# Mamba scan phase: output projection's token tiles, PSUM bank assignment and the RMS statistic after the residual sum

A Trainium2 kernel in raw Bass, reviewed for correctness before it was run.

## The reference

~~~python
import numpy as np
import jax
import jax.numpy as jnp
def _softmax(x, axis=-1):
    return jax.nn.softmax(x, axis=axis)
def _gelu(x):
    return jax.nn.gelu(x, approximate=True)
def _silu(x):
    return jax.nn.silu(x)
def _sigmoid(x):
    return jax.nn.sigmoid(x)
def _layernorm(x, axis=-1, eps=1e-05):
    m = jnp.mean(x, axis=axis, keepdims=True)
    v = jnp.var(x, axis=axis, keepdims=True)
    return (x - m) / jnp.sqrt(v + eps)
def _scatter_add(tgt, idx, src, axis=0):
    return tgt.at[idx].add(src)
def _segment_sum(src, seg, n):
    return jax.ops.segment_sum(src, seg, n)
kernel_name = 'mk_perceiver_d1_seqx_r2_65d88d'
def setup_inputs(seed: int=0):
    np.random.seed(seed)
    _w = jnp.asarray
    def _rec_inputs():
        import jax
        import jax.numpy as jnp
        _rk = jax.random.key(seed)
        x = -0.0002928 + 1 * jax.random.normal(jax.random.fold_in(_rk, 1), (1, 512, 512), jnp.float32)
        _lenS = 512 - jax.random.randint(jax.random.fold_in(_rk, 7), (1,), 0, max(1, 512 // 4) + 1, jnp.int32)
        _lenS2 = 8192 - jax.random.randint(jax.random.fold_in(_rk, 8), (1,), 0, max(1, 8192 // 4) + 1, jnp.int32)
        _ctx_1024P = jax.random.normal(jax.random.fold_in(_rk, 11), (1, 16, 512), jnp.float32)
        _ctx_1024c = jax.random.dirichlet(jax.random.fold_in(_rk, 511), 0.3 * jnp.ones((16,), jnp.float32), (1, 8192))
        _ctx_1024t = jnp.einsum('bsk,bkd->bsd', _ctx_1024c, _ctx_1024P)
        _ctx_1024t = _ctx_1024t * jax.lax.rsqrt(jnp.mean(jnp.square(_ctx_1024t)) + 1e-12) * 0.953939
        ctx_1024 = -1.39393e-06 + 0.999914 * (_ctx_1024t + 0.3 * jax.random.normal(jax.random.fold_in(_rk, 611), (1, 8192, 512), jnp.float32))
        return (x, ctx_1024)
    x, ctx_1024 = _rec_inputs()
    def _L0_xattn_setup():
        import jax, jax.numpy as jnp
        import numpy as np
        EMB = 512
        DM = 64
        NH = 16
        key = jax.random.key(seed)
        ks = jax.random.split(key, 11)
        bs, slen = (2, 1024)
        s = 1.0 / np.sqrt(EMB)
        inp = {'Q': jax.random.normal(ks[0], (bs, slen, EMB), jnp.float32), 'K': jax.random.normal(ks[1], (bs, slen, EMB), jnp.float32), 'V': jax.random.normal(ks[2], (bs, slen, EMB), jnp.float32), 'Wq': jax.random.normal(ks[3], (EMB, DM * NH), jnp.float32) * s, 'bq': jnp.zeros((DM * NH,), jnp.float32), 'Wk': jax.random.normal(ks[4], (EMB, DM * NH), jnp.float32) * s, 'bk': jnp.zeros((DM * NH,), jnp.float32), 'Wv': jax.random.normal(ks[5], (EMB, DM * NH), jnp.float32) * s, 'bv': jnp.zeros((DM * NH,), jnp.float32), 'Wo': jax.random.normal(ks[6], (DM * NH, EMB), jnp.float32) * (1.0 / np.sqrt(DM * NH)), 'bo': jnp.zeros((EMB,), jnp.float32)}
        return inp
    _L0_xattn_all = _L0_xattn_setup()
    _L0_xattn_in = {k: v for k, v in _L0_xattn_all.items() if k in ('Wq', 'bq', 'Wk', 'bk', 'Wv', 'bv', 'Wo', 'bo')}
    del _L0_xattn_all
    def _L0_attn_setup():
        import jax, jax.numpy as jnp
        import numpy as np
        EPS = 1e-06
        D_MODEL = 512
        D_STATE = 16
        D_CONV = 4
        BATCH = 2
        SEQ = 1024
        D_INNER = 2 * D_MODEL
        DT_RANK = D_MODEL // 16
        D_FF = 4 * D_MODEL
        def rmsnorm(x, w):
            return x * w * jax.lax.rsqrt(jnp.mean(x * x, axis=-1, keepdims=True) + EPS)
        def _ssm(h, in_proj_w, conv_w, conv_b, x_proj_w, dt_proj_w, dt_proj_b, A_log, D, out_proj_w):
            d_inner, d_state = A_log.shape
            dt_rank = dt_proj_w.shape[1]
            d_conv = conv_w.shape[-1]
            bsz = h.shape[0]
            xz = jnp.einsum('bld,ed->ble', h, in_proj_w)
            xin, z = jnp.split(xz, 2, axis=-1)
            xc = jnp.swapaxes(xin, 1, 2)
            xc = jax.lax.conv_general_dilated(xc, conv_w, (1,), [(d_conv - 1, 0)], feature_group_count=d_inner)
            xin = jax.nn.silu(jnp.swapaxes(xc + conv_b[:, None], 1, 2))
            x_dbl = jnp.einsum('bld,ed->ble', xin, x_proj_w)
            dt, Bm, Cm = jnp.split(x_dbl, [dt_rank, dt_rank + d_state], axis=-1)
            delta = jax.nn.softplus(jnp.einsum('blr,dr->bld', dt, dt_proj_w) + dt_proj_b)
            A = -jnp.exp(A_log)
            def step(hstate, t):
                delta_t, B_t, C_t, x_t = t
                dA = jnp.exp(delta_t[..., None] * A)
                dBx = (delta_t * x_t)[..., None] * B_t[:, None, :]
                hstate = dA * hstate + dBx
                y = jnp.einsum('bdn,bn->bd', hstate, C_t)
                return (hstate, y)
            tm = lambda a: jnp.swapaxes(a, 0, 1)
            h0 = jnp.zeros((bsz, d_inner, d_state), h.dtype)
            _, ys = jax.lax.scan(step, h0, (tm(delta), tm(Bm), tm(Cm), tm(xin)))
            y = jnp.swapaxes(ys, 0, 1) + xin * D
            return jnp.einsum('bld,ed->ble', y * jax.nn.silu(z), out_proj_w)
        key = jax.random.key(seed)
        ks = jax.random.split(key, 12)
        s = lambda k, shape, scale=0.02: jax.random.normal(k, shape, jnp.float32) * scale
        A_log = jnp.log(jnp.broadcast_to(jnp.arange(1, D_STATE + 1, dtype=jnp.float32), (D_INNER, D_STATE)))
        return {'x': jax.random.normal(ks[0], (BATCH, SEQ, D_MODEL), jnp.float32), 'norm1_w': jnp.ones((D_MODEL,), jnp.float32), 'norm2_w': jnp.ones((D_MODEL,), jnp.float32), 'in_proj_w': s(ks[1], (2 * D_INNER, D_MODEL)), 'conv_w': s(ks[2], (D_INNER, 1, D_CONV), 0.2), 'conv_b': jnp.zeros((D_INNER,), jnp.float32), 'x_proj_w': s(ks[3], (DT_RANK + 2 * D_STATE, D_INNER)), 'dt_proj_w': s(ks[4], (D_INNER, DT_RANK), 0.1), 'dt_proj_b': jax.random.uniform(ks[5], (D_INNER,), jnp.float32, -4.0, -3.0), 'A_log': A_log, 'D': jnp.ones((D_INNER,), jnp.float32), 'out_proj_w': s(ks[6], (D_MODEL, D_INNER)), 'w1': s(ks[7], (D_FF, D_MODEL)), 'w3': s(ks[8], (D_FF, D_MODEL)), 'w2': s(ks[9], (D_MODEL, D_FF))}
    _L0_attn_all = _L0_attn_setup()
    _L0_attn_in = {k: v for k, v in _L0_attn_all.items() if k in ('norm1_w', 'norm2_w', 'in_proj_w', 'conv_w', 'conv_b', 'x_proj_w', 'dt_proj_w', 'dt_proj_b', 'A_log', 'D', 'out_proj_w', 'w1', 'w3', 'w2')}
    del _L0_attn_all
    def _L0_ffn_setup():
        import jax, jax.numpy as jnp
        import numpy as np
        D_MODEL = 512
        N_EXPERTS = 16
        TOP_K = 2
        EXPERT_DIM = 512
        SHARED_DIM = 1024
        B, T = (2, 512)
        key = jax.random.key(seed)
        ks = jax.random.split(key, 7)
        std = 0.02
        return {'x': jax.random.normal(ks[0], (B, T, D_MODEL), dtype=jnp.float32), 'router_w': jax.random.normal(ks[1], (N_EXPERTS, D_MODEL), dtype=jnp.float32) * std, 'gate_up_w': jax.random.normal(ks[2], (N_EXPERTS, D_MODEL, 2 * EXPERT_DIM), dtype=jnp.float32) * std, 'down_w': jax.random.normal(ks[3], (N_EXPERTS, EXPERT_DIM, D_MODEL), dtype=jnp.float32) * std, 'shared_gate_w': jax.random.normal(ks[4], (SHARED_DIM, D_MODEL), dtype=jnp.float32) * std, 'shared_up_w': jax.random.normal(ks[5], (SHARED_DIM, D_MODEL), dtype=jnp.float32) * std, 'shared_down_w': jax.random.normal(ks[6], (D_MODEL, SHARED_DIM), dtype=jnp.float32) * std}
    _L0_ffn_all = _L0_ffn_setup()
    _L0_ffn_in = {k: v for k, v in _L0_ffn_all.items() if k in ('router_w', 'gate_up_w', 'down_w', 'shared_gate_w', 'shared_up_w', 'shared_down_w')}
    del _L0_ffn_all
    return {'x': x, 'ctx_1024': ctx_1024, 'L0_xattn_Wq': _L0_xattn_in['Wq'], 'L0_xattn_bq': _L0_xattn_in['bq'], 'L0_xattn_Wk': _L0_xattn_in['Wk'], 'L0_xattn_bk': _L0_xattn_in['bk'], 'L0_xattn_Wv': _L0_xattn_in['Wv'], 'L0_xattn_bv': _L0_xattn_in['bv'], 'L0_xattn_Wo': _L0_xattn_in['Wo'], 'L0_xattn_bo': _L0_xattn_in['bo'], 'L0_attn_norm1_w': _L0_attn_in['norm1_w'], 'L0_attn_norm2_w': _L0_attn_in['norm2_w'], 'L0_attn_in_proj_w': _L0_attn_in['in_proj_w'], 'L0_attn_conv_w': _L0_attn_in['conv_w'], 'L0_attn_conv_b': _L0_attn_in['conv_b'], 'L0_attn_x_proj_w': _L0_attn_in['x_proj_w'], 'L0_attn_dt_proj_w': _L0_attn_in['dt_proj_w'], 'L0_attn_dt_proj_b': _L0_attn_in['dt_proj_b'], 'L0_attn_A_log': _L0_attn_in['A_log'], 'L0_attn_D': _L0_attn_in['D'], 'L0_attn_out_proj_w': _L0_attn_in['out_proj_w'], 'L0_attn_w1': _L0_attn_in['w1'], 'L0_attn_w3': _L0_attn_in['w3'], 'L0_attn_w2': _L0_attn_in['w2'], 'L0_ffn_router_w': _L0_ffn_in['router_w'], 'L0_ffn_gate_up_w': _L0_ffn_in['gate_up_w'], 'L0_ffn_down_w': _L0_ffn_in['down_w'], 'L0_ffn_shared_gate_w': _L0_ffn_in['shared_gate_w'], 'L0_ffn_shared_up_w': _L0_ffn_in['shared_up_w'], 'L0_ffn_shared_down_w': _L0_ffn_in['shared_down_w']}
def reference(x, ctx_1024, L0_xattn_Wq, L0_xattn_bq, L0_xattn_Wk, L0_xattn_bk, L0_xattn_Wv, L0_xattn_bv, L0_xattn_Wo, L0_xattn_bo, L0_attn_norm1_w, L0_attn_norm2_w, L0_attn_in_proj_w, L0_attn_conv_w, L0_attn_conv_b, L0_attn_x_proj_w, L0_attn_dt_proj_w, L0_attn_dt_proj_b, L0_attn_A_log, L0_attn_D, L0_attn_out_proj_w, L0_attn_w1, L0_attn_w3, L0_attn_w2, L0_ffn_router_w, L0_ffn_gate_up_w, L0_ffn_down_w, L0_ffn_shared_gate_w, L0_ffn_shared_up_w, L0_ffn_shared_down_w):
    import jax
    import jax.numpy as jnp
    def _L0_xattn_ref(Q, K, V, Wq, bq, Wk, bk, Wv, bv, Wo, bo):
        import jax, jax.numpy as jnp
        import numpy as np
        EMB = 512
        DM = 64
        NH = 16
        bs, q_len, _ = Q.shape
        kv_len = K.shape[1]
        scale = 1.0 / np.sqrt(DM)
        q = (scale * (Q @ Wq + bq)).reshape(bs, q_len, NH, DM)
        k = (K @ Wk + bk).reshape(bs, kv_len, NH, DM)
        v = (V @ Wv + bv).reshape(bs, kv_len, NH, DM)
        qk = jnp.einsum('nlhd,nshd->nhls', q, k)
        a = jax.nn.softmax(qk, axis=-1)
        o = jnp.einsum('nhls,nshd->nlhd', a, v).reshape(bs, q_len, NH * DM)
        return o @ Wo + bo
    def _L0_attn_ref(x, norm1_w, norm2_w, in_proj_w, conv_w, conv_b, x_proj_w, dt_proj_w, dt_proj_b, A_log, D, out_proj_w, w1, w3, w2):
        import jax, jax.numpy as jnp
        import numpy as np
        EPS = 1e-06
        D_MODEL = 512
        D_STATE = 16
        D_CONV = 4
        BATCH = 2
        SEQ = 1024
        D_INNER = 2 * D_MODEL
        DT_RANK = D_MODEL // 16
        D_FF = 4 * D_MODEL
        def rmsnorm(x, w):
            return x * w * jax.lax.rsqrt(jnp.mean(x * x, axis=-1, keepdims=True) + EPS)
        def _ssm(h, in_proj_w, conv_w, conv_b, x_proj_w, dt_proj_w, dt_proj_b, A_log, D, out_proj_w):
            d_inner, d_state = A_log.shape
            dt_rank = dt_proj_w.shape[1]
            d_conv = conv_w.shape[-1]
            bsz = h.shape[0]
            xz = jnp.einsum('bld,ed->ble', h, in_proj_w)
            xin, z = jnp.split(xz, 2, axis=-1)
            xc = jnp.swapaxes(xin, 1, 2)
            xc = jax.lax.conv_general_dilated(xc, conv_w, (1,), [(d_conv - 1, 0)], feature_group_count=d_inner)
            xin = jax.nn.silu(jnp.swapaxes(xc + conv_b[:, None], 1, 2))
            x_dbl = jnp.einsum('bld,ed->ble', xin, x_proj_w)
            dt, Bm, Cm = jnp.split(x_dbl, [dt_rank, dt_rank + d_state], axis=-1)
            delta = jax.nn.softplus(jnp.einsum('blr,dr->bld', dt, dt_proj_w) + dt_proj_b)
            A = -jnp.exp(A_log)
            def step(hstate, t):
                delta_t, B_t, C_t, x_t = t
                dA = jnp.exp(delta_t[..., None] * A)
                dBx = (delta_t * x_t)[..., None] * B_t[:, None, :]
                hstate = dA * hstate + dBx
                y = jnp.einsum('bdn,bn->bd', hstate, C_t)
                return (hstate, y)
            tm = lambda a: jnp.swapaxes(a, 0, 1)
            h0 = jnp.zeros((bsz, d_inner, d_state), h.dtype)
            _, ys = jax.lax.scan(step, h0, (tm(delta), tm(Bm), tm(Cm), tm(xin)))
            y = jnp.swapaxes(ys, 0, 1) + xin * D
            return jnp.einsum('bld,ed->ble', y * jax.nn.silu(z), out_proj_w)
        x = x + _ssm(rmsnorm(x, norm1_w), in_proj_w, conv_w, conv_b, x_proj_w, dt_proj_w, dt_proj_b, A_log, D, out_proj_w)
        h = rmsnorm(x, norm2_w)
        mlp = jnp.einsum('blf,df->bld', jax.nn.silu(jnp.einsum('bld,fd->blf', h, w1)) * jnp.einsum('bld,fd->blf', h, w3), w2)
        return x + mlp
    def _L0_ffn_ref(x, router_w, gate_up_w, down_w, shared_gate_w, shared_up_w, shared_down_w):
        import jax, jax.numpy as jnp
        import numpy as np
        D_MODEL = 512
        N_EXPERTS = 16
        TOP_K = 2
        EXPERT_DIM = 512
        SHARED_DIM = 1024
        B, T = (2, 512)
        Bb, Tt, C = x.shape
        N = Bb * Tt
        E = gate_up_w.shape[0]
        logits = jnp.einsum('btc,ec->bte', x, router_w)
        top_vals, top_idx = jax.lax.top_k(logits, TOP_K)
        gates = jax.nn.sigmoid(top_vals)
        xf = x.reshape(N, C)
        sel = top_idx.reshape(N, TOP_K)
        gw = gates.reshape(N, TOP_K)
        w_full = jnp.zeros((N, E), dtype=x.dtype).at[jnp.arange(N)[:, None], sel].add(gw)
        gu = jnp.einsum('nc,ech->neh', xf, gate_up_w)
        gate, up = jnp.split(gu, 2, axis=-1)
        h = jax.nn.silu(gate) * up
        out_all = jnp.einsum('neh,ehc->nec', h, down_w)
        moe = jnp.einsum('ne,nec->nc', w_full, out_all).reshape(Bb, Tt, C)
        sg = jnp.einsum('btc,sc->bts', x, shared_gate_w)
        su = jnp.einsum('btc,sc->bts', x, shared_up_w)
        shared = jnp.einsum('bts,cs->btc', jax.nn.silu(sg) * su, shared_down_w)
        return moe + shared
    x = x + _L0_xattn_ref(_layernorm(x, axis=-1), ctx_1024, ctx_1024, L0_xattn_Wq, L0_xattn_bq, L0_xattn_Wk, L0_xattn_bk, L0_xattn_Wv, L0_xattn_bv, L0_xattn_Wo, L0_xattn_bo)
    x = x + _L0_attn_ref(_layernorm(x, axis=-1), L0_attn_norm1_w, L0_attn_norm2_w, L0_attn_in_proj_w, L0_attn_conv_w, L0_attn_conv_b, L0_attn_x_proj_w, L0_attn_dt_proj_w, L0_attn_dt_proj_b, L0_attn_A_log, L0_attn_D, L0_attn_out_proj_w, L0_attn_w1, L0_attn_w3, L0_attn_w2)
    x = x + _L0_ffn_ref(_layernorm(x, axis=-1), L0_ffn_router_w, L0_ffn_gate_up_w, L0_ffn_down_w, L0_ffn_shared_gate_w, L0_ffn_shared_up_w, L0_ffn_shared_down_w)
    return x
_drawn_inputs = setup_inputs
def setup_inputs(seed=0):
    import zlib
    import numpy as np
    out = dict(_drawn_inputs(seed))
    spreads = {'L0_xattn_bq': (0.0, 0.1),
     'L0_xattn_bk': (0.0, 0.1),
     'L0_xattn_bv': (0.0, 0.1),
     'L0_xattn_bo': (0.0, 0.1),
     'L0_attn_norm1_w': (1.0, 0.2),
     'L0_attn_norm2_w': (1.0, 0.2),
     'L0_attn_conv_b': (0.0, 0.1),
     'L0_attn_D': (1.0, 0.2)}
    factors = {}
    for name, (base, spread) in spreads.items():
        noise = np.random.default_rng([zlib.crc32(name.encode()), seed]).standard_normal(out[name].shape)
        drawn = base * np.exp(spread * noise) if base else spread * noise
        out[name] = jnp.asarray(drawn.astype(out[name].dtype))
    for name, factor in factors.items():
        out[name] = (out[name] * factor).astype(out[name].dtype)
    return out
~~~

## The kernel before

This version passed the check below.

Parts that the change does not touch are left out, as marked.

~~~python
import math
import numpy as np
import concourse.bass as bass
from concourse import mybir
from contextlib import ExitStack
F32 = mybir.dt.float32
F16 = mybir.dt.float16
ALU = mybir.AluOpType
ACT = mybir.ActivationFunctionType
AX = mybir.AxisListType
P = 128
T = 512
D = 512
TT = T // P
DC = D // P
SA = 16.0
SW = 256.0
class Chain:
    def __init__(self, eng, sem):
        self.eng, self.sem, self.n = eng, sem, 0
    def inc(self, ins):
        self.n += 1
        return ins.then_inc(self.sem, 1)
    def wait(self):
        self.eng.wait_ge(self.sem, self.n)
    def done(self, ins):
        self.inc(ins)
        self.wait()
class Space:
    def __init__(self, nc, ctx, prefix):
# ... lines 31 to 36 left out
    def sb(self, name, shape, dt=F32):
        return self.ctx.enter_context(self.nc.sbuf_tensor(f"{self.prefix}_{name}", shape, dt))
    def ps(self, name, shape, dt=F32):
        return self.ctx.enter_context(self.nc.psum_tensor(f"{self.prefix}_{name}", shape, dt))
    def sem(self, name):
        self.sems.append(self.nc.alloc_semaphore(f"{self.prefix}_{name}"))
# ... lines 43 to 48 left out
NH = 16
DH = 64
S = 8192
CK = 512
NCK = S // CK
PAIRS = NH // 2
KT = S // P
WC = 2048
TW = 3
WT = TW * (NCK // 2 - 1)
def latent_queries(nc, keep, x, wq, bq, wk, wv, bk, ctxT, q_dram):
    with ExitStack() as ctx:
        m = Space(nc, ctx, "lq")
        N = NH * DH
# ... lines 63 to 113 left out
        def _(act):
            def split(n):
                w, cols = halves[n]
                act.wait_ge(w_in[n % 3], 16 * (n // 3 + 1))
                nc.scalar.activation(his[w][:, :, cols], wf[n % 3][:, :, :], ACT.Copy, scale=SW).then_inc(wh_ready, 1)
            act.wait_ge(var_ready, 1)
            nc.scalar.activation(rows.sd[:, :], rows.var[:, :], ACT.Sqrt).then_inc(sd_ready, 1)
            split(0)
            for c in range(DC):
# ... lines 123 to 186 left out
LOG_P_MAX = math.log(256.0)
ONE_K = 256.0
SCORE = 1.0 / (SA * SA * 8)
BURSTS = (18, 36, 54, 71, 88, 105, 122, 139, 156, 173, 190)
def context_keys_values(nc, keep, ctxT, kd, vd, m_dram, mrow, m_out, wpack, wsplit):
    with ExitStack() as ctx:
# ... lines 193 to 219 left out
        VT = 2 * (CK // P)
# ... lines 221 to 230 left out
        def _(sp):
# ... lines 232 to 234 left out
            def store_weights(i, e, more):
# ... lines 236 to 239 left out
                if more:
                    load_weights(i + 1, e)
            def chunk(g, par, i, tiles, more):
                if more or g in (0, NCK - 3):
                    sp.wait_ge(ch_ready, g + 1)
# ... lines 245 to 278 left out
        def _(pool):
            def chunk(g, par, uses, i, tiles):
                nxt = 1 - par
                for n in range(8):
# ... lines 283 to 293 left out
                    nc.gpsimd.tensor_tensor(vs[par][:, hs, kt, DH:2 * DH],
                                            vf[:, n % 4, :].rearrange("p (h d) -> p h d", d=DH),
                                            vs[par][:, hs, kt, 0:DH], ALU.subtract).then_inc(vl_ready, 1)
                    if after:
                        nc.gpsimd.tensor_tensor(cl[nxt][:, :, :], cf[nxt][:, :, :], ch[nxt][:, :, :],
# ... lines 299 to 305 left out
        def _(act):
            def chunk(g, par, uses, i, tiles):
                act.wait_ge(k_out[par], 64 * (uses + 1))
                act.wait_ge(v_out[par], 16 * (uses + 1))
# ... lines 310 to 347 left out
        def _(dve):
# ... lines 349 to 360 left out
            for e in range(TW):
                dve.sem_inc(t_out[e], 32)
            def maxima(g, tiles):
                for m in tiles:
                    if isinstance(g, int) and g == 0 and m < TT:
                        continue
                    dve.wait_ge(s1_ready, g * (PAIRS * TT * 2) + (m - TT + 1) * 2)
                    nc.vector.reduce_max(mx[:, bass.ds(g * (NH * TT) + 2 * (m - TT), 2)], s1[:, m % 3, :, :],
                                         AX.X).then_inc(s1_max, 1)
            def chunk(g, par, uses, i, tiles):
                for n in range(8):
                    for burst, at in enumerate(BURSTS):
# ... lines 373 to 388 left out
        def _(pe):
            def scores(g, par, tiles):
                for m in tiles:
                    if isinstance(g, int) and g == 0 and m < TT:
# ... lines 393 to 395 left out
                    for e in range(2):
                        rows = slice(e * DH, (e + 1) * DH)
                        nc.tensor.matmul(s1[:, m % 3, e, :], keep.qh[rows, j, t * P:(t + 1) * P],
                                         keys[rows, j, :], start=True, stop=True,
                                         tile_position=(rows.start, 0)).then_inc(s1_ready, 1)
            def scores_free(g, tiles):
                if isinstance(g, int) and g == 0 and tiles[-1] < TT:
                    return
                pe.wait_ge(kh_ready, PAIRS * g + tiles[-1] // TT)
                pe.wait_ge(s1_max, g * (PAIRS * TT) + tiles[0] - TT + 2)
            def chunk(g, par, uses, i, tiles):
                def units(at, bank, pairs, done):
                    for k in range(12):
# ... lines 409 to 435 left out
RING = 8
FULL = 4
SUMS_AT, SCALE_AT, HIGH_AT, LOW_AT, CUT = 8, 14, 16, 18, 20
EPS1, EPS2 = 1e-5, 1e-6
LAG = 1
HP = KT // 2
SP = 4
HS = HP // SP
NST = 3
NQ = 4
DVE_HI = (1, 3, 5, 7)
def act_highs(n):
    return n // 8 * (8 - len(DVE_HI)) + sum(k not in DVE_HI for k in range(n % 8))
def attention(nc, keep, x, q_dram, m_dram, m_out, kd, vd, sums, r_dram, bv, bo, n1w, wsplit, xs_dram):
    with ExitStack() as ctx:
# ... lines 451 to 486 left out
        QP = HP // NQ
        QK = S // NQ
        CONST_PAIRS = (0, 2, QP, 2 * QP, 3 * QP)
        def load_queries(eng, first, end, sem):
            src = q_dram.rearrange("s (h d) t -> s d h t", d=DH)
            for q, s, at in ((qh, 0, 0), (ql, 1, 0), (qh, 0, DH)):
                eng.dma_start(q[at:at + DH, first * T:end * T].rearrange("d (h t) -> d h t", t=T),
                              src[s][:, first:end, :]).then_inc(sem, 16)
        @block.sync
        def _(sp):
# ... lines 497 to 601 left out
        def _(act):
# ... lines 603 to 624 left out
            high(PAIRS - 1)
            act.wait_ge(var_ready, 1)
            nc.scalar.activation(both[1][:, :, :], both[0][:, :, :], ACT.Sqrt).then_inc(sd_ready, 1)
            for c in range(DC):
# ... lines 629 to 631 left out
        def _(dve):
# ... lines 633 to 682 left out
            for t in range(TT):
                own.inc(nc.vector.tensor_tensor(xs[:, t, :], xs[:, t, :], bob, ALU.add))
            own.wait()
            for t in range(TT):
                dve.wait_ge(y_ready, t + 1)
# ... lines 688 to 690 left out
                own.inc(nc.vector.bn_aggr(bn_mv[:, t, :], bn_st[:, t, :]))
            own.wait()
            var, sd, rs, tmp = both
            own.done(nc.vector.tensor_scalar(var[:, 0, :], bn_mv[:, :, 1], EPS1, None, ALU.add))
            nc.vector.scalar_tensor_tensor(var[:, 1, :], var[:, 0, :], EPS2, bn_mv[:, :, 1], ALU.mult,
                                           ALU.add).then_inc(var_ready, 1)
            dve.wait_ge(var_ready, 1)
            dve.wait_ge(sd_ready, 1)
            own.done(nc.vector.reciprocal(rs[:, :, :], sd[:, :, :]))
# ... lines 700 to 786 left out
class W:
    O = (0, 2)
    IN = (2, 4)
# ... lines 790 to 792 left out
    OUT = (18, 2)
    SMALL = (20, 1)
# ... lines 795 to 798 left out
UNSCALE = 1.0 / (SA * SW)
def root(nc, own, sd, var, rs, tmp):
    own.done(nc.vector.reciprocal(rs, sd))
    own.done(nc.vector.tensor_tensor(tmp, rs, rs, ALU.mult))
    own.done(nc.vector.tensor_tensor(tmp, tmp, var, ALU.mult))
    own.done(nc.vector.tensor_scalar(tmp, tmp, -0.5, 1.5, ALU.mult, ALU.add))
    own.done(nc.vector.tensor_tensor(rs, rs, tmp, ALU.mult))
def row_factor(nc, dve, own, src, st, mv, var, sd, rs, tmp, var_ready, sd_ready, n, eps, rms, rows_in=None):
    for t in range(TT):
        if rows_in:
            dve.wait_ge(rows_in[t], 16)
        own.inc(nc.vector.bn_stats(st[:, t, :], src[:, t, :]))
    own.wait()
    for t in range(TT):
        own.inc(nc.vector.bn_aggr(mv[:, t, :], st[:, t, :]))
    own.wait()
    if rms:
        own.done(nc.vector.tensor_tensor(tmp[:, :], mv[:, :, 0], mv[:, :, 0], ALU.mult))
        own.done(nc.vector.tensor_tensor(tmp[:, :], tmp[:, :], mv[:, :, 1], ALU.add))
        nc.vector.tensor_scalar(var[:, :], tmp[:, :], eps, None, ALU.add).then_inc(var_ready, 1)
    else:
        nc.vector.tensor_scalar(var[:, :], mv[:, :, 1], eps, None, ALU.add).then_inc(var_ready, 1)
    dve.wait_ge(var_ready, n)
    dve.wait_ge(sd_ready, n)
    root(nc, own, sd[:, :], var[:, :], rs[:, :], tmp[:, :])
# ... lines 824 to 828 left out
def transpose_rows(nc, src, dst, ident, ready):
    for c in range(DC):
        for t in range(TT):
            last = nc.tensor.transpose(dst[:, c, t * P:(t + 1) * P], src[:, t, c * P:(c + 1) * P], ident[:, :])
        last.then_inc(ready, 1)
def product(nc, out, pairs, start=True, stop=True):
    for n, (a, b) in enumerate(pairs):
        last = nc.tensor.matmul(out, a, b, start=(start and n == 0), stop=(stop and n == len(pairs) - 1))
    return last
def three(ah, al, bh, bl):
    return [(ah, bh), (ah, bl), (al, bh)]
DI = 1024
DIC = DI // P
DS = 16
DR = 32
HN = 2
PASSES = DS // HN
NOW_Z = 2
POOL_OUT = (1, 4)
def scan_rows(keep, first):
    return [keep.big[first + q // 4][:, q % 4 * WC:(q % 4 + 1) * WC].bitcast(F32)
            .rearrange("p (n t) -> p n t", t=T) for q in range(PASSES)]
def mamba_inputs(nc, keep, convw, convb, dtb, a_log, dskip, xd_dram, wsplit):
    with ExitStack() as ctx:
# ... lines 853 to 880 left out
        DVE_Z, ACT_Z = range(DIC + NOW_Z, DIC + 5), range(DIC + 5, 2 * DIC)
# ... lines 882 to 904 left out
        def _(act):
# ... lines 906 to 910 left out
            def gate(f, func):
                act.wait_ge(p_ready, f + 1)
                nc.scalar.activation(keep.zs[:, f - DIC, :], zp[:, f % 4, :], func, scale=UNSCALE).then_inc(p_read, 1)
            act.wait_ge(pad, 1)
            nc.scalar.activation(warm[:, :], keep.zero[:, :], ACT.Silu)
            act.wait_ge(conv_in, 48)
            act.wait_ge(pad, 2)
            for f in range(DIC):
                act.wait_ge(p_ready, f + 1)
                nc.scalar.activation(xp[:, f, 3:], zp[:, f % 4, :], ACT.Copy, scale=UNSCALE).then_inc(p_read, 1)
                act.wait_ge(p_read, f + 1)
                nc.scalar.activation(soft[:, f, :], xp[:, f, 0:T], ACT.Copy, scale=cw[:, f, 0:1]).then_inc(tap_ready, 1)
# ... lines 923 to 926 left out
            act.wait_ge(xd_ready, 1)
            nc.scalar.activation(xd[:, :], xdp, ACT.Copy, scale=UNSCALE).then_inc(xd_read, 1)
            act.wait_ge(xd_read, 1)
            for n in range(2):
# ... lines 931 to 947 left out
        def _(dve):
# ... lines 949 to 970 left out
            for f in range(DIC):
                dve.wait_ge(d_ready, f + 1)
                nc.vector.tensor_scalar(pre[:, f, :], dp[f % 4], UNSCALE, db[:, f:f + 1],
                                        ALU.mult, ALU.add).then_inc(pre_ready, 1)
            for f in DVE_Z:
                dve.wait_ge(p_ready, f + 1)
                nc.vector.tensor_scalar(keep.zs[:, f - DIC, :], zp[:, f % 4, :], UNSCALE, None,
                                        ALU.mult).then_inc(z_read, 1)
            dve.wait_ge(pre_ready, DIC)
# ... lines 980 to 988 left out
        def _(pe):
            def x_proj(c):
                pe.wait_ge(xil_ready, c + 1)
                last = product(nc, xdp, three(xpw[0][:, c, :], xpw[1][:, c, :], xih[:, c, :], xil[:, c, :]),
                               start=(c == 0), stop=(c == DIC - 1))
                if c == DIC - 1:
                    last.then_inc(xd_ready, 1)
            def project(f, some=slice(0, 3 * DC)):
# ... lines 997 to 1000 left out
                cols = slice(f * P, (f + 1) * P)
                last = product(nc, zp[:, f % 4, :], [p for c in range(DC) for p in
                                                     three(wh[:, c, cols], wl[:, c, cols], keep.hh[:, c, :],
                                                           keep.hl[:, c, :])][some],
                               start=(some.start == 0), stop=(some.stop == 3 * DC))
# ... lines 1006 to 1011 left out
                    nc.tensor.matmul(dp[c % 4], dtw[:, c * P:(c + 1) * P], ds[:, :], start=True,
                                     stop=True).then_inc(d_ready, 1)
            for f in range(DIC + 1):
                project(f)
            pe.wait_ge(small_in, 32)
            for c in range(DIC):
                x_proj(c)
            project(DIC + 1)
            pe.wait_ge(dtw_in, 48)
            pe.wait_ge(dh_ready, 2)
            pe.wait_ge(dl_ready, 1)
            delta(range(0, 4))
            project(DIC + 2, slice(0, 6))
            delta(range(4, 6))
            project(DIC + 2, slice(6, 12))
            delta(range(6, 8))
            for f in range(DIC + 3, 2 * DIC):
                project(f)
DF = 2048
DFC = DF // P
def load_gates(eng, keep, wsplit, cols, sem, which=range(2)):
    for n in which:
        at = (W.W1[0], W.W3[0])[n]
        for s in range(2):
            eng.dma_start(keep.big[2 * n + s].rearrange("p (c n) -> p c n", c=DC)[:, :, cols],
                          wsplit[s][:, at:at + DC, cols]).then_inc(sem, 16)
def mamba_scan(nc, keep, n2w, xd_dram, wsplit):
    with ExitStack() as ctx:
        m = Space(nc, ctx, "ms")
        bb, cc = (scan_rows(keep, first) for first in (0, 2))
        aneg, dk, u, ident, zero = keep.aneg, keep.dk, keep.u, keep.ident, keep.zero
        RB, RC, RS = 3, 3, 2
        b = [m.sb(f"b{i}", [P, HN, T]) for i in range(RB)]
        hc = [m.sb(f"hc{i}", [P, HN, T]) for i in range(RC)]
        xk = m.sb("xk", [P, 2, T])
        y = m.sb("y", [P, 2, T])
        hs = m.ps("hs", [P, RS, HN, T])
        yp = m.ps("yp", [P, T])
        op = m.ps("op", [P, TT - 1, D])
        tiles = [op[:, t, :] for t in range(TT - 1)] + [hs[:, 0, 0, :]]
        o_ready = m.sem("o_ready")
        rows, nw, nws = Rows(m), m.sb("nw", [P, DC]), m.sb("nws", [P, DC])
        h_rows = [hc[t // HN][:, t % HN, :] for t in range(TT)]
        hT = [hs[:, 0, 1, :], hs[:, 1, 0, :], hs[:, 1, 1, :], yp[:, :]]
        own_dve, next_in, n_in, var_ready, sd_ready, nws_ready = (
            m.sem(n) for n in ("own_dve", "next_in", "n_in", "var_ready", "sd_ready", "nws_ready"))
        h_ready, hT_ready, hh_ready, hl_ready = (m.sem(n) for n in ("h_ready", "hT_ready", "hh_ready", "hl_ready"))
        wh, wl = keep.hidden, keep.outl
        first_ready, zs_ready = m.sem("first_ready"), m.sem("zs_ready")
        last_low = m.sem("last_low")
        da_ready, scanned, summed = (m.sem(n) for n in ("da_ready", "scanned", "summed"))
        dve_hc, pool_hc = m.sem("dve_hc"), m.sem("pool_hc")
        u_ready, b_ready, xk_ready = m.sem("u_ready"), m.sem("b_ready"), m.sem("xk_ready")
        c_in = [m.sem(f"c_in{q}") for q in range(PASSES)]
        w_in = m.sem("w_in")
        y_ready, yh_ready, yl_ready = (m.sem(n) for n in ("y_ready", "yh_ready", "yl_ready"))
        block = ctx.enter_context(nc.Block())
        passes = [(f, q) for f in range(DIC) for q in range(PASSES)]
        NP = len(passes)
        def pool_passes(n):
            return n // PASSES * len(POOL_OUT) + sum(q in POOL_OUT for q in range(n % PASSES))
        def wait_states(eng, i):
            if i % PASSES in POOL_OUT:
                eng.wait_ge(scanned, i + 1)
            else:
                eng.wait_ge(dve_hc, i + 1 - pool_passes(i))
        def wait_outputs(eng, i):
            if i % PASSES in POOL_OUT:
                eng.wait_ge(pool_hc, pool_passes(i + 1))
            else:
                eng.wait_ge(dve_hc, i + 1 - pool_passes(i))
        @block.sync
        def _(sp):
            for q in range(PASSES):
                sp.dma_start(cc[q], xd_dram[DS + q * HN:DS + (q + 1) * HN, :].partition_broadcast(P)).then_inc(c_in[q], 16)
            load_split(sp, wsplit, W.OUT, keep.hidden.rearrange("p c n -> p (c n)"),
                       keep.outl.rearrange("p c n -> p (c n)"), w_in)
            sp.dma_start(nw[:, :], n2w).then_inc(n_in, 16)
            sp.wait_ge(b_ready, NP - 1)
            load_gates(sp, keep, wsplit, slice(0, DF // 2), next_in, (0,))
            sp.wait_ge(dve_hc, NP - pool_passes(NP))
            sp.wait_ge(pool_hc, pool_passes(NP))
            load_gates(sp, keep, wsplit, slice(0, DF // 2), next_in, (1,))
            sp.wait_ge(next_in, 64)
        @block.gpsimd
        def _(pool):
            def output(i):
                q = i % PASSES
                pool.wait_ge(scanned, i + 1)
# ... lines 1101 to 1103 left out
            def low(f):
                pool.wait_ge(yh_ready, f + 1)
                nc.gpsimd.tensor_tensor(keep.yl[:, f, :], y[:, f % 2, :], keep.yh[:, f, :],
                                        ALU.subtract).then_inc(yl_ready, 1)
            for i, (f, q) in enumerate(passes):
# ... lines 1109 to 1111 left out
                    pool.wait_ge(u_ready, f)
                if i >= RB:
                    pool.wait_ge(scanned, i - RB + 1)
                if i == 1:
                    pool.wait_ge(first_ready, 1)
                if i:
                    nc.gpsimd.tensor_tensor(b[i % RB][:, :, :], u[:, :].unsqueeze(1).to_broadcast([P, HN, T]),
                                            bb[q], ALU.mult).then_inc(b_ready, 1)
                if i >= RB - 1 and (i - RB + 1) % PASSES in POOL_OUT:
                    output(i - RB + 1)
                if q == 5 and f:
                    low(f - 1)
            for i in range(NP - RB + 1, NP):
                if i % PASSES in POOL_OUT:
                    output(i)
        @block.scalar
        def _(act):
            def high(f):
                act.wait_ge(y_ready, f + 1)
                nc.scalar.activation(keep.yh[:, f, :], y[:, f % 2, :], ACT.Copy).then_inc(yh_ready, 1)
            for i, (f, q) in enumerate(passes):
                if i >= RS:
                    wait_states(act, i - RS)
                nc.scalar.activation(hs[:, i % RS, :, 0], zero[:, :], ACT.Copy)
                for n in range(HN):
                    s = q * HN + n
                    last = nc.scalar.activation(hs[:, i % RS, n, 1:], keep.delta[:, f, 1:], ACT.Exp,
                                                scale=aneg[:, f, s:s + 1])
                last.then_inc(da_ready, 1)
                if q == 0:
                    if f >= 2:
                        act.wait_ge(summed, PASSES * (f - 2) + 1)
                    nc.scalar.activation(xk[:, f % 2, :], keep.xin[:, f, :], ACT.Copy,
                                         scale=dk[:, f:f + 1]).then_inc(xk_ready, 1)
                if q == 2 and f:
                    high(f - 1)
                if i == 3:
                    nc.scalar.activation(keep.zs[:, NOW_Z:, :], keep.zs[:, NOW_Z:, :], ACT.Silu).then_inc(zs_ready, 1)
            high(DIC - 1)
            act.wait_ge(var_ready, 1)
            nc.scalar.activation(rows.sd[:, :], rows.var[:, :], ACT.Sqrt).then_inc(sd_ready, 1)
            act.wait_ge(nws_ready, 1)
            for c in range(DC):
                act.wait_ge(hT_ready, c + 1)
                nc.scalar.activation(keep.hh[:, c, :], hT[c], ACT.Copy, scale=nws[:, c:c + 1]).then_inc(hh_ready, 1)
        @block.vector
        def _(dve):
            def gate(f):
                dve.wait_ge(summed, PASSES * (f + 1))
                if f >= NOW_Z:
                    dve.wait_ge(zs_ready, 1)
                if f >= 2:
                    dve.wait_ge(yl_ready, f - 1)
                nc.vector.scalar_tensor_tensor(y[:, f % 2, :], yp[:, :], SA, keep.zs[:, f, :], ALU.mult,
                                               ALU.mult).then_inc(y_ready, 1)
            for i, (f, q) in enumerate(passes):
                h = hs[:, i % RS, :, :]
                flat = h.rearrange("p n t -> p (n t)")
                if i:
                    dve.wait_ge(b_ready, i)
                else:
                    nc.vector.tensor_tensor(b[0][:, :, :], u[:, :].unsqueeze(1).to_broadcast([P, HN, T]),
                                            bb[0], ALU.mult).then_inc(first_ready, 1)
                    dve.wait_ge(first_ready, 1)
                dve.wait_ge(da_ready, i + 1)
                if i >= RC:
                    dve.wait_ge(summed, i - RC + 1)
                out = hc[i % RC][:, :, :]
                nc.vector.tensor_tensor_scan((out if q in POOL_OUT else h).rearrange("p n t -> p (n t)"), flat,
                                             b[i % RB].rearrange("p n t -> p (n t)"), 0.0,
                                             ALU.mult, ALU.add).then_inc(scanned, 1)
                if q not in POOL_OUT:
                    dve.wait_ge(scanned, i + 1)
                    if f == 0:
                        dve.wait_ge(c_in[q], 16)
                    nc.vector.tensor_tensor(out, h, cc[q], ALU.mult).then_inc(dve_hc, 1)
                if q == 0 and f:
                    gate(f - 1)
            gate(DIC - 1)
            dve.wait_ge(n_in, 16)
            nc.vector.tensor_scalar(nws[:, :], nw[:, :], SA, None, ALU.mult).then_inc(nws_ready, 1)
            dve.wait_ge(yh_ready, DIC)
            nc.vector.tensor_tensor(keep.yl[:, DIC - 1, :], y[:, (DIC - 1) % 2, :], keep.yh[:, DIC - 1, :],
                                    ALU.subtract).then_inc(last_low, 1)
            own = Chain(dve, own_dve)
            st, mv, var, sd, rs, tmp = rows.all
            for t in range(TT):
                dve.wait_ge(o_ready, t + 1)
                own.done(nc.vector.scalar_tensor_tensor(keep.a[:, t, :], tiles[t], UNSCALE, keep.a[:, t, :],
                                                        ALU.mult, ALU.add))
                own.done(nc.vector.bn_stats(st[:, t, :], keep.a[:, t, :]))
                own.inc(nc.vector.bn_aggr(mv[:, t, :], st[:, t, :]))
            own.wait()
            own.done(nc.vector.tensor_tensor(tmp[:, :], mv[:, :, 0], mv[:, :, 0], ALU.mult))
            own.done(nc.vector.tensor_tensor(tmp[:, :], tmp[:, :], mv[:, :, 1], ALU.add))
            nc.vector.tensor_scalar(var[:, :], tmp[:, :], EPS2, None, ALU.add).then_inc(var_ready, 1)
            dve.wait_ge(var_ready, 1)
            dve.wait_ge(sd_ready, 1)
            root(nc, own, sd[:, :], var[:, :], rs[:, :], tmp[:, :])
            dve.wait_ge(nws_ready, 1)
            for t in range(TT):
                nc.vector.tensor_scalar(h_rows[t], keep.a[:, t, :], rs[:, t:t + 1], None, ALU.mult).then_inc(h_ready, 1)
            for c in range(DC):
                dve.wait_ge(hh_ready, c + 1)
                nc.vector.scalar_tensor_tensor(keep.hl[:, c, :], hT[c], nws[:, c:c + 1], keep.hh[:, c, :],
                                               ALU.mult, ALU.subtract).then_inc(hl_ready, 1)
        @block.tensor
        def _(pe):
            def out_proj(j, ts):
                if j < DIC - 1:
                    pe.wait_ge(yl_ready, j + 1)
                else:
                    pe.wait_ge(last_low, 1)
                for t in ts:
                    tok = slice(t * P, (t + 1) * P)
                    last = product(nc, tiles[t], three(keep.yh[:, j, tok], keep.yl[:, j, tok], wh[:, j, :], wl[:, j, :]),
                                   start=(j == 0), stop=(j == DIC - 1))
                    if j == DIC - 1:
                        last.then_inc(o_ready, 1)
            for i, (f, q) in enumerate(passes):
                if q == 0:
                    if f:
                        pe.wait_ge(y_ready, f)
                    pe.wait_ge(xk_ready, f + 1)
                    nc.tensor.matmul(yp[:, :], ident[:, :], xk[:, f % 2, :], start=True, stop=False)
                wait_outputs(pe, i)
                for n in range(HN):
                    last = nc.tensor.matmul(yp[:, :], ident[:, :], hc[i % RC][:, n, :],
                                            start=False, stop=(q == PASSES - 1 and n == HN - 1))
                last.then_inc(summed, 1)
                if q == 7 and f:
                    if f == 1:
                        pe.wait_ge(w_in, 32)
                    out_proj(f - 1, range(TT - 1))
            for j in range(DIC - 1):
                out_proj(j, (TT - 1,))
            out_proj(DIC - 1, range(TT))
            pe.wait_ge(y_ready, DIC)
            pe.wait_ge(h_ready, TT)
            for c in range(DC):
                for t in range(TT):
                    last = nc.tensor.transpose(hT[c][:, t * P:(t + 1) * P], h_rows[t][:, c * P:(c + 1) * P], ident[:, :])
                last.then_inc(hT_ready, 1)
NE = 16
EH = 512
EHC = EH // P
class ExpertPlaces:
    def __init__(self, keep):
        b = keep.big
        f32 = lambda t: t.bitcast(F32)
        self.gf = [f32(b[i][:, :]).rearrange("p (c n) -> p c n", c=DC) for i in (0, 2)]
        self.df = [f32(b[1][:, i * 2 * WC:(i + 1) * 2 * WC]).rearrange("p (c n) -> p c n", c=EHC) for i in range(2)]
        self.gh, self.gl = ([b[3][:, i * 2 * WC:(i + 1) * 2 * WC].rearrange("p (c n) -> p c n", c=DC)] for i in range(2))
def gated_mlp(nc, keep, wsplit, gate_up, down):
    with ExitStack() as ctx:
        m = Space(nc, ctx, "gm")
        w1h, w1l, w3h, w3l = (b.rearrange("p (c n) -> p c n", c=DC) for b in keep.big)
        ex = ExpertPlaces(keep)
        w2h, w2l = (m.sb(n, [P, DFC, D], F16) for n in ("w2h", "w2l"))
        sg, mf = m.sb("sg", [P, 2, T]), m.sb("mf", [P, 2, T])
        mh, ml = (m.sb(n, [P, DFC, T], F16) for n in ("mh", "ml"))
        rows = Rows(m)
        parts = (slice(0, TT - 1), slice(TT - 1, TT))
        gp, up = m.ps("gp", [P, 2, T]), m.ps("up", [P, 2, T])
        op = m.ps("op", [P, TT, D])
        w_in, w2_in, own_dve = m.sem("w_in"), m.sem("w2_in"), m.sem("own_dve")
        next_in, next_h, next_l = m.sem("next_in"), m.sem("next_h"), m.sem("next_l")
        g_ready, u_ready, sg_ready, mf_ready, mh_ready, ml_ready = (
            m.sem(n) for n in ("g_ready", "u_ready", "sg_ready", "mf_ready", "mh_ready", "ml_ready"))
        o_ready, var_ready, sd_ready = m.sem("o_ready"), m.sem("var_ready"), m.sem("sd_ready")
        block = ctx.enter_context(nc.Block())
        @block.sync
        def _(sp):
            load_gates(sp, keep, wsplit, slice(DF // 2, DF), w_in)
            load_split(sp, wsplit, W.W2, w2h.rearrange("p c n -> p (c n)"), w2l.rearrange("p c n -> p (c n)"), w2_in)
# ... lines 1287 to 1291 left out
        def _(act):
            for f in range(DFC):
                act.wait_ge(g_ready, f + 1)
                if f >= 2:
                    act.wait_ge(mf_ready, f - 1)
                nc.scalar.activation(sg[:, f % 2, :], gp[:, f % 2, :], ACT.Silu, scale=UNSCALE).then_inc(sg_ready, 1)
                if f:
                    act.wait_ge(mf_ready, f)
# ... lines 1300 to 1304 left out
            for n, ts in enumerate(parts):
                act.wait_ge(var_ready, n + 1)
                nc.scalar.activation(rows.sd[:, ts], rows.var[:, ts], ACT.Sqrt).then_inc(sd_ready, 1)
        @block.vector
        def _(dve):
# ... lines 1310 to 1313 left out
            for f in range(DFC):
# ... lines 1315 to 1318 left out
                dve.wait_ge(sg_ready, f + 1)
                nc.vector.scalar_tensor_tensor(mf[:, f % 2, :], up[:, f % 2, :], SA * UNSCALE, sg[:, f % 2, :],
                                               ALU.mult, ALU.mult).then_inc(mf_ready, 1)
            for t in range(TT):
                own.inc(nc.vector.tensor_tensor(keep.x1[:, t, :], keep.x1[:, t, :], keep.a[:, t, :], ALU.add))
            low(DFC - 2)
            low(DFC - 1)
            dve.wait_ge(next_h, 1)
            nc.vector.scalar_tensor_tensor(ex.gl[0], ex.gf[0], SW, ex.gh[0], ALU.mult,
                                           ALU.subtract).then_inc(next_l, 1)
            own.wait()
            for n, ts in enumerate(parts):
                for t in range(ts.start, ts.stop):
                    dve.wait_ge(o_ready, t + 1)
                    own.done(nc.vector.scalar_tensor_tensor(keep.x1[:, t, :], op[:, t, :], UNSCALE, keep.x1[:, t, :],
                                                            ALU.mult, ALU.add))
                    own.done(nc.vector.bn_stats(rows.st[:, t, :], keep.x1[:, t, :]))
                    own.done(nc.vector.bn_aggr(rows.mv[:, t, :], rows.st[:, t, :]))
                nc.vector.tensor_scalar(rows.var[:, ts], rows.mv[:, ts, 1], EPS1, None, ALU.add).then_inc(var_ready, 1)
                dve.wait_ge(var_ready, n + 1)
                dve.wait_ge(sd_ready, n + 1)
                root(nc, own, rows.sd[:, ts], rows.var[:, ts], rows.rs[:, ts], rows.tmp[:, ts])
# ... lines 1341 to 1344 left out
        def _(pe):
# ... lines 1346 to 1360 left out
            for t in range(TT):
                tok = slice(t * P, (t + 1) * P)
                for j in range(DFC):
                    if t == 0:
                        pe.wait_ge(ml_ready, j + 1)
                    last = product(nc, op[:, t, :], three(mh[:, j, tok], ml[:, j, tok], w2h[:, j, :], w2l[:, j, :]),
                                   start=(j == 0), stop=(j == DFC - 1))
                last.then_inc(o_ready, 1)
TOP = 2
OVER = (TOP * T - 1) // (P + 1)
SLOTS = NE + OVER
def experts(nc, keep, xs_dram, ys_dram, wsplit, gate_up, down, out):
    with ExitStack() as ctx:
# ... lines 1374 to 1394 left out
        RX = 3
# ... lines 1396 to 1429 left out
        SETS = SLOTS + 2
# ... lines 1431 to 1523 left out
        def _(act):
# ... lines 1525 to 1538 left out
            def shared(h):
                for j in range(EHC):
                    act.wait_ge(g_ready, h * EHC + j + 1)
                    nc.scalar.activation(sg[:, j, :], gp[:, j % 2, :], ACT.Silu, scale=UNSCALE).then_inc(sg_ready, 1)
                    if h and j == 0:
                        high_slot(SLOTS - 1)
# ... lines 1545 to 1560 left out
            def result(s):
                act.wait_ge(sy_ready, s + 1)
                if s >= 2:
                    act.wait_ge(y_out[s % 2], 16 * (s // 2))
                nc.scalar.activation(yc[s % 2][:, :], op[:, s % TT, :], ACT.Copy, scale=UNSCALE).then_inc(yc_ready, 1)
            def slot(s):
                w = s + 1
                act.wait_ge(sg_done, s + 1)
                nc.scalar.activation(ssg[:, :], sgp, ACT.Silu, scale=UNSCALE).then_inc(ssg_ready, 1)
                if s:
                    high_slot(s - 1)
# ... lines 1572 to 1577 left out
                else:
                    act.wait_ge(o_ready, TT)
                down_in(w + 1)
                split_down(w + 1, 0)
# ... lines 1582 to 1596 left out
        def _(dve):
# ... lines 1598 to 1616 left out
            def add(h):
                for t in range(TT):
                    dve.wait_ge(o_ready, h * TT + t + 1)
                    dve.wait_ge(o_read, TT + h * (TT + TOP * TT) + t)
                    nc.vector.scalar_tensor_tensor(keep.x1[:, t, :], op[:, t, :], UNSCALE, keep.x1[:, t, :],
# ... lines 1622 to 1630 left out
            def choose():
                dve.wait_ge(l_ready, TT)
                nc.vector.tensor_scalar(lg[:, :, :], lp, UNSCALE, None, ALU.mult).then_inc(lg_ready, 1)
                dve.wait_ge(lg_ready, 1)
                dve.wait_ge(consts, 2 * NE + OVER + 3)
# ... lines 1636 to 1735 left out
        def _(pe):
            def positions():
# ... lines 1738 to 1741 left out
                last.then_inc(pos_ready, 1)
                product(nc, count, [(ones[:, :], mask[:, k, :]) for k in range(TT)]).then_inc(pos_ready, 1)
            def down_shared(h):
                w = h * (SETS - 1)
                pe.wait_ge(dl_ready, w * 2 + 2)
                for t in range(TT):
# ... lines 1748 to 1752 left out
                    for j in range(EHC):
                        if t == 0:
                            pe.wait_ge(ml_ready, h * EHC + j + 1)
                        last = product(nc, op[:, t, :], three(mh[:, j, tok], ml[:, j, tok],
                                                              dh[w % 2][:, j, :], dl[w % 2][:, j, :]),
                                       start=(j == 0), stop=(j == EHC - 1))
                    last.then_inc(o_ready, 1)
            def shared(h):
                w = h * (SETS - 1)
# ... lines 1762 to 1861 left out
def program(nc, x, ctxT, wq, bq, wk, bk, wv, bv, bo, n1w, n2w, convw, convb, dtb, a_log, dskip, wpack, gate_up,
            down, out):
    def scratch(name, shape, dt=F32):
        return nc.dram_tensor(name, shape, dt).ap()
# ... lines 1866 to 1937 left out
def kernel(**inputs):
# ... lines 1939 to 1942 left out
    args = [nc.dram_tensor(k, v.shape, mybir.dt.from_np(v.dtype), kind="ExternalInput").ap()
            for k, v in arrays.items()]
    out = nc.dram_tensor("out", [T, D], F32, kind="ExternalOutput").ap()
# ... lines 1946 to 1949 left out
~~~

## The change

The change moves most of the last token tile's output projection inside the scan, where the tensor engine has slack. Tile 0's first six contractions go into an early PSUM bank. The vector engine folds them into `keep.a` during the last feature block, and the freed bank then takes tile 3, leaving only tile 0's last two contractions and the other tiles' last one for the tail. The RMS statistic moves from `bn_stats`/`bn_aggr` on the vector engine to a `Square` activation with an accumulator output on the scalar engine, so that it overlaps the residual sums.

~~~diff
--- before.py
+++ after.py
@@ -1047,19 +1047,22 @@
         y = m.sb("y", [P, 2, T])
         hs = m.ps("hs", [P, RS, HN, T])
         yp = m.ps("yp", [P, T])
         op = m.ps("op", [P, TT - 1, D])
-        tiles = [op[:, t, :] for t in range(TT - 1)] + [hs[:, 0, 0, :]]
-        o_ready = m.sem("o_ready")
+        EARLY = DIC - 2
+        early, tiles = op[:, 0, :], [hs[:, 0, 0, :], op[:, 1, :], op[:, 2, :], op[:, 0, :]]
+        LAST_AT = {2: (0, 1), 3: (2, 3), 5: (4, 5)}
+        o_ready, early_ready, early_read = m.sem("o_ready"), m.sem("early_ready"), m.sem("early_read")
+        sum_ready, ss = m.sem("sum_ready"), m.sb("ss", [P, TT])
         rows, nw, nws = Rows(m), m.sb("nw", [P, DC]), m.sb("nws", [P, DC])
         h_rows = [hc[t // HN][:, t % HN, :] for t in range(TT)]
         hT = [hs[:, 0, 1, :], hs[:, 1, 0, :], hs[:, 1, 1, :], yp[:, :]]
         own_dve, next_in, n_in, var_ready, sd_ready, nws_ready = (
             m.sem(n) for n in ("own_dve", "next_in", "n_in", "var_ready", "sd_ready", "nws_ready"))
         h_ready, hT_ready, hh_ready, hl_ready = (m.sem(n) for n in ("h_ready", "hT_ready", "hh_ready", "hl_ready"))
         wh, wl = keep.hidden, keep.outl
         first_ready, zs_ready = m.sem("first_ready"), m.sem("zs_ready")
-        last_low = m.sem("last_low")
+        last_low, ss_ready = m.sem("last_low"), m.sem("ss_ready")
         da_ready, scanned, summed = (m.sem(n) for n in ("da_ready", "scanned", "summed"))
         dve_hc, pool_hc = m.sem("dve_hc"), m.sem("pool_hc")
         u_ready, b_ready, xk_ready = m.sem("u_ready"), m.sem("b_ready"), m.sem("xk_ready")
         c_in = [m.sem(f"c_in{q}") for q in range(PASSES)]
@@ -1147,8 +1150,13 @@
                     high(f - 1)
                 if i == 3:
                     nc.scalar.activation(keep.zs[:, NOW_Z:, :], keep.zs[:, NOW_Z:, :], ACT.Silu).then_inc(zs_ready, 1)
             high(DIC - 1)
+            act.wait_ge(last_low, 1)
+            for t in range(TT):
+                act.wait_ge(sum_ready, t + 1)
+                nc.scalar.activation(y[:, t % 2, :], keep.a[:, t, :], ACT.Square,
+                                     accum_out=ss[:, t:t + 1]).then_inc(ss_ready, 1)
             act.wait_ge(var_ready, 1)
             nc.scalar.activation(rows.sd[:, :], rows.var[:, :], ACT.Sqrt).then_inc(sd_ready, 1)
             act.wait_ge(nws_ready, 1)
             for c in range(DC):
@@ -1186,9 +1194,14 @@
                         dve.wait_ge(c_in[q], 16)
                     nc.vector.tensor_tensor(out, h, cc[q], ALU.mult).then_inc(dve_hc, 1)
                 if q == 0 and f:
                     gate(f - 1)
+                if f == DIC - 1 and q == 1:
+                    dve.wait_ge(early_ready, 1)
+                    nc.vector.scalar_tensor_tensor(keep.a[:, 0, :], early, UNSCALE, keep.a[:, 0, :],
+                                                   ALU.mult, ALU.add).then_inc(early_read, 1)
             gate(DIC - 1)
+            dve.wait_ge(early_read, 1)
             dve.wait_ge(n_in, 16)
             nc.vector.tensor_scalar(nws[:, :], nw[:, :], SA, None, ALU.mult).then_inc(nws_ready, 1)
             dve.wait_ge(yh_ready, DIC)
             nc.vector.tensor_tensor(keep.yl[:, DIC - 1, :], y[:, (DIC - 1) % 2, :], keep.yh[:, DIC - 1, :],
@@ -1196,16 +1209,13 @@
             own = Chain(dve, own_dve)
             st, mv, var, sd, rs, tmp = rows.all
             for t in range(TT):
                 dve.wait_ge(o_ready, t + 1)
-                own.done(nc.vector.scalar_tensor_tensor(keep.a[:, t, :], tiles[t], UNSCALE, keep.a[:, t, :],
-                                                        ALU.mult, ALU.add))
-                own.done(nc.vector.bn_stats(st[:, t, :], keep.a[:, t, :]))
-                own.inc(nc.vector.bn_aggr(mv[:, t, :], st[:, t, :]))
-            own.wait()
-            own.done(nc.vector.tensor_tensor(tmp[:, :], mv[:, :, 0], mv[:, :, 0], ALU.mult))
-            own.done(nc.vector.tensor_tensor(tmp[:, :], tmp[:, :], mv[:, :, 1], ALU.add))
-            nc.vector.tensor_scalar(var[:, :], tmp[:, :], EPS2, None, ALU.add).then_inc(var_ready, 1)
+                nc.vector.scalar_tensor_tensor(keep.a[:, t, :], tiles[t], UNSCALE, keep.a[:, t, :],
+                                               ALU.mult, ALU.add).then_inc(sum_ready, 1)
+            dve.wait_ge(ss_ready, TT)
+            dve.wait_ge(sum_ready, TT)
+            nc.vector.tensor_scalar(var[:, :], ss[:, :], 1.0 / D, EPS2, ALU.mult, ALU.add).then_inc(var_ready, 1)
             dve.wait_ge(var_ready, 1)
             dve.wait_ge(sd_ready, 1)
             root(nc, own, sd[:, :], var[:, :], rs[:, :], tmp[:, :])
             dve.wait_ge(nws_ready, 1)
@@ -1223,10 +1233,15 @@
                 else:
                     pe.wait_ge(last_low, 1)
                 for t in ts:
                     tok = slice(t * P, (t + 1) * P)
-                    last = product(nc, tiles[t], three(keep.yh[:, j, tok], keep.yl[:, j, tok], wh[:, j, :], wl[:, j, :]),
-                                   start=(j == 0), stop=(j == DIC - 1))
+                    first = t == 0 and j < EARLY
+                    last = product(nc, early if first else tiles[t],
+                                   three(keep.yh[:, j, tok], keep.yl[:, j, tok], wh[:, j, :], wl[:, j, :]),
+                                   start=(j == 0 or (t == 0 and j == EARLY)),
+                                   stop=(j == DIC - 1 or (first and j == EARLY - 1)))
+                    if first and j == EARLY - 1:
+                        last.then_inc(early_ready, 1)
                     if j == DIC - 1:
                         last.then_inc(o_ready, 1)
             for i, (f, q) in enumerate(passes):
                 if q == 0:
@@ -1241,11 +1256,14 @@
                 last.then_inc(summed, 1)
                 if q == 7 and f:
                     if f == 1:
                         pe.wait_ge(w_in, 32)
-                    out_proj(f - 1, range(TT - 1))
-            for j in range(DIC - 1):
-                out_proj(j, (TT - 1,))
+                    out_proj(f - 1, range(TT - 1) if f - 1 < EARLY else range(1, TT))
+                if f == DIC - 1 and q in LAST_AT:
+                    pe.wait_ge(early_read, 1)
+                    for j in LAST_AT[q]:
+                        out_proj(j, (TT - 1,))
+            out_proj(EARLY, (0,))
             out_proj(DIC - 1, range(TT))
             pe.wait_ge(y_ready, DIC)
             pe.wait_ge(h_ready, TT)
             for c in range(DC):
~~~

## The check

The check is the build for the chip, then a run in the instruction-level simulator with its race detector on. The run must end, and the outputs must be finite and agree with the reference within bounds. The ways it can end:

A. it passes
B. a data race: two accesses to the same memory (SBUF, PSUM or DRAM) that nothing orders, a PSUM bank conflict among them
C. a semaphore race: a wait that different increments can meet, or an increment or clear that is not ordered with a wait and can change what the wait sees
D. deadlock or hang: instructions wait on each other for ever, whether the build finds the cycle, the simulator stops, or the run times out
E. NaN or inf turns up in an output or on the way
F. wrong values: finite, but they differ from the reference by more than the check allows
G. a read of memory that was never written or still holds another tile's data, or an access out of bounds
H. the build refuses the kernel: no space, an operand or instruction that the hardware rules do not allow, or a check of the builder such as low-precision accumulation
I. the chip stops the program with an error

## The review, before the run

Constants: DIC = PASSES = 8, NP = 64, TT = 4, EARLY = 6, RS = 2, RC = 3.

**Contraction coverage.**
- Tile 0 takes j = 0..5 into `early` (op bank 0) from `range(TT - 1)` at f = 1..6. It takes j = 6 from `out_proj(EARLY, (0,))` and j = 7 from the final call, both into `hs[:, 0, 0, :]`.
- Tiles 1 and 2 take j = 0..5, then j = 6 from `range(1, TT)` at f = 7, then j = 7.
- Tile 3 takes j = 0..5 from `LAST_AT`, j = 6 from `range(1, TT)`, and j = 7 at the end.
- Every (t, j) pair occurs once. Start flags fall on j = 0, and on j = 6 for tile 0's second group. Stop falls on j = 5 for `early` and on j = 7 elsewhere. Each group owns a whole 2 KiB bank, so no start clears another open group.

**Bank op 0, used twice.**
- PE increments `early_ready` on the last matmul of j = 5, at i = 55.
- DVE waits for it at i = 57, reads the bank and increments `early_read`.
- PE runs `pe.wait_ge(early_read, 1)` at i = 58 before tile 3's start matmul. While DVE reads, PE may write op banks 1 and 2, which are other banks.

**Deadlock at that exchange.**
- DVE at i = 57 needs PE through i = 55. That needs `yl_ready >= 6`: pool `low(5)` at i = 53, ACT `high(5)` at i = 50, DVE `gate(5)` at i = 48. All of these come earlier.
- `summed` is incremented before `out_proj` in the same trip, so `gate(6)` does not wait for the projection.
- The `LAST_AT` calls need `yl_ready` of at most 6, already reached. No cycle.

**Bank hs[:, 0, 0, :].** Its last scan user is i = 62. PE passes `wait_outputs` for 62 and 63 before the post-loop call. `dve_hc` follows ACT's write, the scan and the multiply. `hT` uses the other hs banks and yp.

**keep.a.** The early sum is followed by `dve.wait_ge(early_read, 1)` before tile 0 is read again. ACT reads each row block after `sum_ready >= t + 1`. DVE waits `sum_ready` = 4 before forming `h_rows`. No later write occurs in this phase.

**y as throwaway output of Square.**
- For y[:, 1], `act.wait_ge(last_low, 1)` covers DVE's last read.
- For y[:, 0], pool's `low(6)` reads it and increments `yl_ready` to 7. PE waits for 7 before j = 6, then `o_ready`, then `sum_ready`, then ACT. This is ordered transitively.
- ACT's own `high` reads precede those same chains.

**Least trusted place: ACT writes y[:, 0] at t = 0 and t = 2, and y[:, 1] at t = 1 and t = 3, with no wait on `ss_ready` between them.** This is write after write on one engine, and nothing reads the values. The Trainium skill's PSUM page describes the ScalarE queue as strict FIFO. The passing code already relies on ordered completion there: `da_ready` is attached only to the last of three activations. A detector that demanded a semaphore for same-engine overwrites would object; one concerned with read after write would not.

**Semaphore counts.** `early_ready` 1, `early_read` 1, `sum_ready` 4, `ss_ready` 4 and `o_ready` 4 (PE, t = 0..3) each have one producing engine. Each wait matches a reachable prefix. The tail chain `last_low`, `o_ready`, `sum_ready`, `ss_ready`, `var_ready`, `sd_ready` is acyclic.

**Numerics.** Mean squared plus variance equals the mean of squares, so `ss / D + EPS2` is the same quantity in fp32. All four columns of `ss` are written by the accumulator output before they are read. `early` and the final tile both carry `UNSCALE`.

**Resources.** PSUM stays at 4 + 1 + 3 = 8 banks. The new SBUF tensor `ss` holds 16 bytes per partition, and four semaphores are added. Part of the allocation code is not shown, but this phase is unlikely to be the tightest.

Chances: A 84%, B 8%, C 1%, D 1%, E 1%, F 2%, G 1%, H 2%, I 0%.
Forecast: A.

## The result

The version failed with a data race.

~~~text
RaceCondition: Single-core race (core 0)
WRITE(ms_y) without proper synchronization with prior op WRITE(ms_y) which is Activation instruction #1665, but this WRITE is only synchronized with Activation instructions through #1664.
Prior Instruction I-7503 : ACT Activation wait:S[ms_sum_ready]>=1 out=[dt.float32@ms_y_set:[[1024, 128], [1, 512]], dt.float32@ms_ss_set:[[4, 128], [1, 1]]] in=[dt.float32@keep_a_set:[[2048, 128], [1, 512]], 0, 1, 0] func=ActivationFunctionType.Square  update:S[ms_ss_ready]++1
Current Instruction I-7507 : ACT Activation wait:S[ms_sum_ready]>=3 out=[dt.float32@ms_y_set:[[1024, 128], [1, 512]], dt.float32@ms_ss_set+2:[[4, 128], [1, 1]]] in=[dt.float32@keep_a_set+1024:[[2048, 128], [1, 512]], 0, 1, 0] func=ActivationFunctionType.Square  update:S[ms_ss_ready]++1
  Fil
~~~

## The repair

A later version passed the same check. Against the failing version:

~~~diff
--- before.py
+++ after.py
@@ -1148,18 +1148,20 @@
                                          scale=dk[:, f:f + 1]).then_inc(xk_ready, 1)
                 if q == 2 and f:
                     high(f - 1)
                 if i == 3:
                     nc.scalar.activation(keep.zs[:, NOW_Z:, :], keep.zs[:, NOW_Z:, :], ACT.Silu).then_inc(zs_ready, 1)
             high(DIC - 1)
             act.wait_ge(last_low, 1)
             for t in range(TT):
                 act.wait_ge(sum_ready, t + 1)
+                if t >= 2:
+                    act.wait_ge(ss_ready, t - 1)
                 nc.scalar.activation(y[:, t % 2, :], keep.a[:, t, :], ACT.Square,
                                      accum_out=ss[:, t:t + 1]).then_inc(ss_ready, 1)
             act.wait_ge(var_ready, 1)
             nc.scalar.activation(rows.sd[:, :], rows.var[:, :], ACT.Sqrt).then_inc(sd_ready, 1)
             act.wait_ge(nws_ready, 1)
             for c in range(DC):
                 act.wait_ge(hT_ready, c + 1)
                 nc.scalar.activation(keep.hh[:, c, :], hT[c], ACT.Copy, scale=nws[:, c:c + 1]).then_inc(hh_ready, 1)
         @block.vector
~~~

## Why

**The lines.** The fault is in the new loop on the scalar engine:

`act.wait_ge(sum_ready, t + 1)`
`nc.scalar.activation(y[:, t % 2, :], keep.a[:, t, :], ACT.Square, accum_out=ss[:, t:t + 1]).then_inc(ss_ready, 1)`

The elementwise squares are not wanted. Only the accumulator column `ss[:, t:t + 1]` is used, so the squares go to `y` as scratch. `y` has two halves and TT is 4. Trips 0 and 2 therefore both write `y[:, 0, :]`, and trips 1 and 3 both write `y[:, 1, :]`.

**The message.** The prior instruction waits for `ms_sum_ready >= 1`, which is trip t = 0. The current one waits for `ms_sum_ready >= 3`, which is trip t = 2. Both write `ms_y` from the same offset, while their accumulator outputs differ (`ms_ss_set` and `ms_ss_set+2`).

The words "only synchronized with Activation instructions through #1664" follow from the waits:

- Trip 2 waits for the third increment of `sum_ready`, which the vector engine makes.
- The latest point of the scalar engine that the vector engine has waited for by then is `dve.wait_ge(yh_ready, DIC)`, which is `high(DIC - 1)`.
- No other activation lies between `high(DIC - 1)` and the Square of t = 0. If the numbers count activations and not separate waits, `high(DIC - 1)` is #1664.
- The semaphore that marks the Square of t = 0 as finished is `ss_ready`. Its only wait is `dve.wait_ge(ss_ready, TT)`, after all four `sum_ready` increments.

No chain of waits therefore runs from the end of trip 0 to the start of trip 2. The checker did not take the order of these two overlapping writes in the scalar engine's program as ordering, so it reports write after write. Trips 1 and 3 have the same gap by the code. The report shows the first pair only.

**The repair.** Its two lines, `if t >= 2:` and `act.wait_ge(ss_ready, t - 1)`, are the whole difference.

- Trip 2 waits for `ss_ready >= 1` and trip 3 for `ss_ready >= 2`.
- Only the Squares increment this semaphore, one each. The values mean that the Square of t = 0, and then those of t = 0 and t = 1, have completed.
- The wait cannot hang, because the increments it needs come from earlier trips of the same loop.

It is a real ordering, not a way around the check: the second write to each half starts only after the first has completed. It does not change any value that is read later.

The rest of the change has nothing to do with the failure. The early bank, the `LAST_AT` schedule, the split groups of tile 0 and the new variance formula are the same in the repaired version, which passed.

**Not settled.** Whether the failing version's outputs agreed with the reference is not shown. A scratch with four parts, one per trip, would also remove the overlap. It was not run.

## On a chip

Harm is unlikely, and probably only the checker objects. After these Squares nothing in this phase reads `y`, and the four columns of `ss` are disjoint, so it does not matter which write to a half of `y` lands last. This rests on the code and on the Trainium skill's PSUM page, which calls the ScalarE queue strict FIFO; no chip run is shown.

## The review in hindsight

The review found the exact place, with the right trips and the missing wait on `ss_ready`, named it as least trusted, and then gave B 8% and forecast A.

The step that went wrong is "The passing code already relies on ordered completion there: `da_ready` is attached only to the last of three activations." Those three activations write disjoint parts of one `hs` slot: column 0, and then columns 1 onward for each n. They show only that a later increment stands for earlier instructions of the engine. They do not show that two overlapping writes without a wait are accepted.

The guess that the detector would mind only read after write was not checked against the code either. Wherever the scalar engine writes the same bytes again in this phase of the passing kernel, a wait stands before it. `wait_states(act, i - RS)` guards `hs`, and `act.wait_ge(summed, PASSES * (f - 2) + 1)` guards `xk`. The tensor engine's accumulating matmuls in the passing kernel do write one bank several times with nothing between, but no scalar engine line of this phase overwrites a buffer that way, so the phase held no precedent for that engine. "Nothing reads the values" settles correctness, not whether the two writes are ordered.

The other findings, on PSUM banks, counts, deadlock and numerics, held: the repaired version keeps all of that code and passed.

## What to carry to other kernels

When an instruction's main output is thrown away and only its accumulator output matters, trace the scratch buffer like any other: count its parts against the trips, and find the wait that separates two writes to the same part. The race detector reported two writes by one engine to the same bytes even though program order put them in sequence. When citing older code as a precedent, check that its writes overlap in the same way; an increment on the last of several disjoint writes says nothing about overwriting.
